# A change to a kernel

A Trainium2 kernel in raw Bass. Each change is traced through the code before it is run; then its result is given, and at the end why.

## The inputs

From the reference program:

~~~python
kernel_name = 'mk_adaln_ffn_d1_seqx_r4_8bed85'
~~~

The reference program's inputs, by name, type and shape:

~~~text
x: float32 [64, 64, 1024]
cond_128: float32 [64, 128]
fside_S_0: float32 [64]
L0_cond_weight: float32 [64, 16, 9]
L0_cond_c_weight: float32 [64, 128]
L0_ffn_gate: float32 [8, 16]
L0_ffn_kernel: float32 [1024, 1024]
L0_ffn_bias: float32 [1024]
L0_ffn_lora_A: float32 [16, 32, 1024]
L0_ffn_lora_B: float32 [16, 1024, 32]
L0_ffn_lora_A_shared: float32 [32, 1024]
L0_ffn_lora_B_shared: float32 [1024, 32]
~~~

## The kernel

This version passes the check below. Parts that the changes do not touch are left out, as marked.

~~~python
import numpy as np
import concourse.bass as bass
from concourse import mybir
from contextlib import ExitStack
F32 = mybir.dt.float32
F32R = mybir.dt.float32r
ALU = mybir.AluOpType
ACT = mybir.ActivationFunctionType
AX = mybir.AxisListType
P = 128
NS, C, L = 64, 64, 1024
D = 1024
G, CG, TAPS = 4, 16, 9
CD = 128
NL, R = 16, 32
NB = 8
SB = NS // NB
J = 8
CH, CL = 4, 4
MB = L // J + 1
HALO = TAPS // 2
KC = 8
R8, RQ = 8, R // 8
STACK = 3 * R
ROWS = STACK + 2
PAD = J - 1
WIN = 2 * J
XM = [0, 17, 33, 49, 66, 82, 98, 114, MB]
XC = len(XM) - 1
XH = 4
XSPLIT = XM[XH]
XLOAD = XSPLIT * J - HALO
# ... lines 33 to 45 stand in the diff
    ctx = ExitStack()
    with ctx:
        def sb(name, shape, dt=F32):
            return ctx.enter_context(nc.sbuf_tensor(name, shape, dt))
        def ps(name, shape):
            return ctx.enter_context(nc.psum_tensor(name, shape, F32))
        def sem(name):
            return ctx.enter_context(nc.semaphore(name))
        def early(*specs):
            with ExitStack() as own:
                return [own.enter_context(nc.sbuf_tensor(*s)) for s in specs]
        w_hi = sb("w_hi", [P, KC, D], F32R)
        w_raw, = early(("w_raw", [P, KC, D], F32))
        w_lo = sb("w_lo", [P, KC, D], F32R)
        y_hi0, y_lo0 = sb("y_hi0", [P, 2, KC, P], F32R), sb("y_lo0", [P, 2, KC, P], F32R)
        z_all, = early(("z_all", [C, WIN, CG, J], F32))
        as_st, bs_st, as_rep, bs_rep = early(("as_st", [P, KC, P], F32R), ("bs_st", [P, D], F32R),
                                             ("as_rep", [P, L], F32), ("bs_rep", [P, R, R], F32))
# ... lines 64 to 81 stand in the diff
            ("w_pad", [C, CG, PAD + TAPS + PAD], F32), ("cond_nat", [NS, CD], F32), ("cw_nat", [C, CD], F32),
            ("cond_t", [CD, NS], F32), ("cw_rep", [P, G, J, CG], F32), ("cbias", [1, C], F32),
            ("bias_rep", [1, G, J, CG], F32), ("ones", [1, NS], F32), ("gate_nat", [NB, NL], F32),
            ("gate_rep", [NB, NL, R8], F32), ("diag", [P, R8], F32))
# ... lines 86 to 93 stand in the diff
        spare = ps("spare", [P, 512])
        rank = ps("rank", [P, 512])
        ident_ready, halo_zero, pad_zero = sem("ident_ready"), sem("halo_zero"), sem("pad_zero")
        cw_in, cond_in, cbias_in, gate_in = sem("cw_in"), sem("cond_in"), sem("cbias_in"), sem("gate_in")
        as_in, bs_in, bias_in, bias_put = sem("as_in"), sem("bs_in"), sem("bias_in"), sem("bias_put")
        x_first = [sem(f"x_first{i}") for i in range(2)]
        kern_in = [sem(f"kern_in{ma}") for ma in range(4)]
        la_in, lb_in = [sem(f"la_in{q}") for q in range(RQ)], sem("lb_in")
        z_done, t_tr, thi_done, tlo_done = sem("z_done"), sem("t_tr"), sem("thi_done"), sem("tlo_done")
        cond_tr, cond_cp, cwrep_done, biasrep_done = sem("cond_tr"), sem("cond_cp"), sem("cwrep_done"), sem("biasrep_done")
        ctx_mm, ctx_done = sem("ctx_mm"), sem("ctx_done")
        gate_cp, gate_tr, diag_done, gmix_done = sem("gate_cp"), sem("gate_tr"), sem("diag_done"), sem("gmix_done")
        bs_turned, bs_hi, bs_lo = sem("bs_turned"), sem("bs_hi"), sem("bs_lo")
        as_hi, as_lo = sem("as_hi"), sem("as_lo")
        bias_split, ones_put = sem("bias_split"), sem("ones_put")
        w_mm, w_sum, whi_done, wlo_done = sem("w_mm"), sem("w_sum"), sem("whi_done"), sem("wlo_done")
# ... lines 110 to 116 stand in the diff
        ax_ready, ax_half, ax_summed = sem("ax_ready"), sem("ax_half"), sem("ax_summed")
        axhi_done, axlo_done = sem("axhi_done"), sem("axlo_done")
        tile_done, main_free = sem("tile_done"), sem("main_free")
        res_in = [sem(f"res_in{g}") for g in range(G)]
        stored = [sem(f"stored{g}") for g in range(G)]
# ... lines 122 to 142 stand in the diff
            at, end = ((0, XLOAD), (XLOAD, L))[half]
            for ch in chs:
                eng.dma_start(x_in[ch * 32:(ch + 1) * 32, :, HALO + at:HALO + end],
                              x_v[ch, 0:32, :, at:end]).then_inc(x_first[half], 16)
# ... lines 147 to 153 stand in the diff
        @block.sync
        def _(sp):
            sp.dma_start(cbias[:, :], cond_bias.rearrange("(a c) -> a c", a=1)).then_inc(cbias_in, 16)
# ... lines 157 to 183 left out
            def store(b, g):
                sp.wait_ge(main_free, b * G + (g + 1))
                put(b, g)
            def put(b, g):
                sp.dma_start(out_t[g, bass.ds(b * SB, SB)], res[:, g, :]).then_inc(stored[g], 16)
            sp.wait_ge(bs_hi, 1)
            sp.wait_ge(bs_lo, 1)
            load_res(0, 0)
# ... lines 192 to 198 stand in the diff
            for oh in range(2):
                for q, part in enumerate((be_hi, be_lo, be_hi)):
                    sp.dma_start(b_cur[q * R:(q + 1) * R, oh * 512:(oh + 1) * 512].bitcast(F32),
                                 part[oh * 64:oh * 64 + R, 0, :].bitcast(F32)).then_inc(b_first, 16)
            sp.wait_ge(be_hid, RQ)
            sp.wait_ge(be_lod, RQ)
            for i, part in enumerate((be_hi, be_lo)):
# ... lines 206 to 245 left out
            for h in range(2):
                sp.wait_ge(main_free, NB * G + h)
                half = slice(h * 512, (h + 1) * 512)
# ... lines 249 to 252 left out
        def _(pool):
            nc.gpsimd.memset(ident[:, :], 0.0).then_inc(ident_ready, 1)
            pool.wait_ge(ident_ready, 1)
            nc.gpsimd.affine_select(out=ident[:, :], in_=ident[:, :], compare_op=ALU.not_equal, fill=1.0,
                                    base=0, pattern=[[-1, P]], channel_multiplier=1).then_inc(ident_ready, 1)
            nc.gpsimd.memset(ones[:, :], 1.0).then_inc(biasrep_done, 1)
            pool.wait_ge(cbias_in, 16)
            nc.gpsimd.tensor_copy(bias_rep[:, :, :, :], cbias[:, :].rearrange("a (g c) -> a g c", g=G)
# ... lines 261 to 286 stand in the diff
                                        ALU.subtract).then_inc(wlo_done, 1)
# ... lines 288 to 294 stand in the diff
                                    ALU.subtract).then_inc(bias_split, 1)
            pool.wait_ge(bias_split, 2)
            w_low(0)
            w_low(1)
# ... lines 299 to 307 stand in the diff
                pool.wait_ge(be_hid, b4 + 1)
                nc.gpsimd.tensor_tensor(be_lo[:, b4, :], be_raw[:, b4, :], be_hi[:, b4, :].bitcast(F32),
                                        ALU.subtract).then_inc(be_lod, 1)
# ... lines 311 to 324 stand in the diff
            x_low(2, 0, 1)
            unit(0, 1)
            with pool.Fori(1, NB - 1) as b:
                unit(b, 0)
                unit(b, 1)
            unit(NB - 1, 0, low=False)
        @block.scalar
        def _(act):
# ... lines 333 to 339 left out
            nc.scalar.activation(cond_t[:, :], rank[:, 0:NS], ACT.Copy).then_inc(cond_cp, 1)
            for w in range(2):
                act.wait_ge(t_tr, w + 1)
# ... lines 343 to 371 stand in the diff
            def a_high(b):
                nc.scalar.activation(a_part(0), a_row(b), ACT.Copy).then_inc(ahi_done, 1)
            def ax_high(u):
                act.wait_ge(ax_ready, u + 1)
                nc.scalar.activation(ax_sum[:, :], rank[R:2 * R, 0:2 * P], ACT.Copy).then_inc(ax_half, 1)
# ... lines 377 to 399 stand in the diff
                nc.scalar.activation(be_hi[:, b4, :], be_raw[:, b4, :], ACT.Copy).then_inc(be_hid, 1)
# ... lines 401 to 410 stand in the diff
                    ax_high(u)
# ... lines 412 to 425 stand in the diff
            unit(0, 1, rank_first=False)
            with act.Fori(1, NB - 1) as b:
                unit(b, 0)
                unit(b, 1)
            unit(NB - 1, 0, low=False)
            unit(NB - 1, 1, y=False, low=False)
        @block.vector
        def _(dve):
            nc.vector.memset(w_pad[:, :, 0:PAD], 0.0).then_inc(pad_zero, 1)
# ... lines 435 to 440 stand in the diff
            dve.wait_ge(cw_in, 16)
            wide = PAD + TAPS + PAD
            nc.vector.tensor_copy(z_all[:, :, :, :], bass.AP(w_pad[:, :, :].tensor, 0, [[CG * wide, C], [1, WIN], [wide, CG], [1, J]])
                                  ).then_inc(z_done, 1)
            dve.wait_ge(cond_cp, 1)
            nc.vector.tensor_copy(cw_rep[:, :, :, :], rank[:, NS:NS + C].rearrange("p (g c) -> p g c", g=G)
# ... lines 447 to 452 stand in the diff
                                        part.bitcast(F32), ALU.subtract).then_inc(tlo_done, 1)
            def x_turn(b, c):
                m0, m1 = XM[c], XM[c + 1]
                blocks = x_in[:, :, :].rearrange("p c (m j) -> p m c j", j=J)[:, m0:m1]
                nc.vector.transpose(x_tr[:, m0:m1, :, :].rearrange("p m n g -> p m (n g)"), blocks).then_inc(xt_done, 1)
            def x_turns(b, c0, c1):
# ... lines 459 to 466 stand in the diff
                u = b * 2 + h
                t, mh = order[i]
                dve.wait_ge(conv_ready, u * CT + (i + 1))
                if not (first and i < 2):
                    dve.wait_ge(y_turned, u * CT + (i - 1))
                term = ctx_all[:, 2 * h + t, bass.ds(b * SB, SB)].unsqueeze(1).broadcast_to([P, 64, SB])
                nc.vector.tensor_tensor(y_add[:, i % 2, :].rearrange("p (m n) -> p m n", n=SB),
                                        conv[i % 2][:, :].rearrange("p (m n) -> p m n", n=SB),
                                        term, ALU.add).then_inc(conv_free, 1)
                if first and i >= 2:
                    dve.wait_ge(y0_lo, i - 1)
                elif not first and isinstance(u, int) and u == 1 and i < 2:
                    dve.wait_ge(y0_lo, i + 3)
                elif not first:
                    dve.wait_ge(ylo_done, u * CT + (i - 1 - CT))
# ... lines 482 to 487 stand in the diff
                nc.vector.tensor_tensor(y_part(y_lo, 0, t, mh), y_stage[:, i % 2, :],
# ... lines 489 to 495 stand in the diff
                dve.wait_ge(kern_in[k // 2], 64)
                dve.wait_ge(w_mm, m + 1)
                nc.vector.tensor_tensor(w_raw[:, k, half], w_bank(m), w_raw[:, k, half], ALU.add).then_inc(w_sum, 1)
            def a_turn(q):
                dve.wait_ge(a_mm, q + 1)
                nc.vector.transpose(a_eff[:, :, :, q * R8:(q + 1) * R8].rearrange("p (h b) k r -> p h k b r", h=2),
                                    a_out(q)).then_inc(a_done, 1)
            def b_turn(s):
                dve.wait_ge(b_mm, s + 1)
# ... lines 505 to 511 stand in the diff
            t_low(0)
            t_low(1)
            x_first_low(0)
            dve.wait_ge(ctx_mm, 1)
            nc.vector.tensor_copy(ctx_all[:, :, :], rank[:, 256:512].rearrange("p (g n) -> p g n", g=G)).then_inc(ctx_done, 1)
            dve.wait_ge(bs_in, 48)
            nc.vector.transpose(bs_t[0:STACK, :].rearrange("r (p o) -> r o p", p=R), bs_rep[0:STACK, :, :]).then_inc(bs_turned, 1)
            dve.wait_ge(diag_done, 1)
            dve.wait_ge(gate_tr, 1)
            nc.vector.tensor_tensor(gmix[:, :, :], diag[:, :].unsqueeze(1).broadcast_to([P, NB, R8]),
                                    spare[:, 0:NB].unsqueeze(2).broadcast_to([P, NB, R8]), ALU.mult).then_inc(gmix_done, 1)
# ... lines 523 to 528 stand in the diff
            y_first_low(1)
            dve.wait_ge(x_first[1], 64)
# ... lines 531 to 543 left out
            y_tile(0, 0, 2, FIRST, first=True)
            y_first_low(2)
            w_add(6)
            w_add(7)
            y_tile(0, 0, 3, FIRST, first=True)
# ... lines 549 to 554 stand in the diff
            w_add(11)
            b_turn(2)
            b_turn(3)
            nc.vector.memset(x_in[:, :, 0:HALO], 0.0).then_inc(halo_zero, 1)
            nc.vector.memset(x_in[:, :, HALO + L:], 0.0).then_inc(halo_zero, 1)
            for m in range(12, 16):
                w_add(m)
            nc.vector.memset(ax_st[STACK:ROWS, :].bitcast(F32), 1.0).then_inc(ones_put, 1)
            y_tile(0, 1, 0)
            y_tile(0, 1, 1)
            def ax_steps(u):
                dve.wait_ge(ax_half, u + 1)
                nc.vector.tensor_tensor(ax_sum[:, :], rank[0:R, 0:2 * P], ax_sum[:, :], ALU.add).then_inc(ax_summed, 1)
                dve.wait_ge(axhi_done, u * 2 + 2)
                nc.vector.tensor_tensor(ax_st[2 * R:STACK, :], ax_sum[:, :],
                                        ax_st[0:R, :].bitcast(F32), ALU.subtract).then_inc(axlo_done, 1)
            def finish(b, g):
# ... lines 572 to 593 stand in the diff
            y_tile(0, 1, 3)
# ... lines 595 to 601 stand in the diff
            unit(NB - 1, 0, turn=False)
            unit(NB - 1, 1, y=False)
            dve.wait_ge(res_in[G - 1], NB * 16)
            for h in range(2):
                half = slice(h * 512, (h + 1) * 512)
                dve.wait_ge(tile_done, NB * G + h)
                nc.vector.tensor_tensor(res[:, G - 1, half], main[1][:, half], res[:, G - 1, half],
                                        ALU.add).then_inc(main_free, 1)
        @block.tensor
        def _(pe):
            mm = nc.tensor.matmul
# ... lines 613 to 617 left out
            for w in range(2):
                for s in range(J):
                    last = nc.tensor.transpose(main[0][:, (w * J + s) * C:(w * J + s + 1) * C],
# ... lines 621 to 626 left out
            for g in range(G):
                cols = rank[:, 256 + g * NS:256 + (g + 1) * NS]
                mm(cols, cw_rep[:, g, :, :].rearrange("p j c -> p (j c)"), cond_t[:, :], start=True, stop=False)
                last = mm(cols, bias_rep[:, g, :, :].rearrange("a j c -> a (j c)"), ones[:, :], start=False, stop=True)
            last.then_inc(ctx_mm, 1)
            def convolve(b, h, i, order=ORDER, first=False):
                u = b * 2 + h
                t, mh = order[i]
# ... lines 635 to 641 stand in the diff
                for lhs, rhs in ((t_hi, x_hi), (t_hi, x_lo), (t_lo, x_hi)):
                    if first and rhs is x_lo:
                        pe.wait_ge((x0_lo, x0_pool)[t], mh + 1)
# ... lines 645 to 659 stand in the diff
                else:
                    pe.wait_ge(w_sum, m - 1)
                mm(w_bank(m), as_st[0:STACK, m // 2, :], bs_st[0:STACK, (m % 2) * 512:(m % 2 + 1) * 512],
                   start=True, stop=True).then_inc(w_mm, 1)
            def mix_a(q):
                pe.wait_ge(la_in[q], 16)
                if q < 2:
                    pe.wait_ge(gmix_done, 1)
# ... lines 668 to 678 stand in the diff
                    pe.wait_ge(conv_free, CT)
                    pe.wait_ge(lb_in, 16)
                else:
                    pe.wait_ge(b_turned, s - 1)
                for oh in range(2):
                    last = mm(conv[s % 2][oh * 64:(oh + 1) * 64, :], gmix[:, :, :].rearrange("p b r -> p (b r)"),
                              lb[:, oh, s * 512:(s + 1) * 512], start=True, stop=True)
                last.then_inc(b_mm, 1)
# ... lines 687 to 692 left out
            def lowrank(t, halves=(0, 1)):
                for n in halves:
                    last = mm(main[t][:, n * 512:(n + 1) * 512], ax_st[0:ROWS, t * P:(t + 1) * P],
                              b_half(n), start=False, stop=True)
                last.then_inc(tile_done, 1)
            def with_a(h):
                for k in range(KC):
                    lhs = a_cur[:, k, :, :].rearrange("p a r -> p (a r)")
                    for y in (y_hi, y_lo):
                        last = mm(rank[0:2 * R, 0:2 * P], lhs, y[h][:, :, k, :],
# ... lines 703 to 720 left out
            def chunk(k, tiles=(0, 1)):
                if 0 in tiles:
                    pe.wait_ge(y0_lo, 2 if k < 4 else 4)
# ... lines 724 to 729 stand in the diff
            convolve(0, 0, 2, FIRST, first=True)
            merge(6)
            merge(7)
            chunk(1)
            convolve(0, 0, 3, FIRST, first=True)
# ... lines 735 to 767 left out
            def unit(b, h, y=True, final=False, late=False):
                u = b * 2 + h
                nb, nh = (b, 1) if h == 0 else (b + 1, 0)
                pe.wait_ge(ylo_done, u * CT - 2)
                pe.wait_ge(main_free, u * 2 - 1)
                for k in range(4):
                    dense(h, 0, k)
                pe.wait_ge(ylo_done, u * CT)
                pe.wait_ge(acur_done, b + 1)
# ... lines 777 to 793 stand in the diff
                        for k in range(KC):
                            dense(h, 1, k, (n,))
                        lowrank(1, (n,))
                    return
# ... lines 798 to 809 stand in the diff
            with pe.Fori(1, NB - 1) as b:
                unit(b, 0)
                unit(b, 1)
            unit(NB - 1, 0)
            unit(NB - 1, 1, y=False, final=True)
# ... lines 815 to 829 left out
~~~

## The check

Each version is built for the chip and then run in the instruction-level simulator with its race detector on. The run must end, and the outputs must be finite and agree with the reference within bounds. A version can fail by a data race, a semaphore race, a deadlock, NaN or inf, wrong values, a read of memory that it has not written, or a refusal by the build. The simulator fills memory that was never written with NaN and refuses most reads of bytes that still belong to an earlier tile.

## Change 1, to the kernel above

~~~diff
--- before.py
+++ after.py
@@ -33,13 +33,16 @@
 FIRST = ((0, 0), (1, 0), (0, 1), (1, 1))
 ORDER = ((0, 0), (0, 1), (1, 0), (1, 1))
 CT = 4
+NP = MB // 2
+FT = 6
+SUM, EVEN, ODD = range(3)
 def adaln_ffn(nc, x, cond, cond_bias, conv_w, cond_w, gate, kern, bias,
               lora_a, lora_b, lora_as, lora_bs, out):
     b_scratch = nc.dram_tensor("b_scratch", [2, NB, R, D], F32, kind="Internal").ap()
     x_v = x.rearrange("n (g ch cl) l -> ch (n g) cl l", g=G, ch=CH)
     x_t = x.rearrange("n (g co) l -> g n co l", g=G)
     out_t = out.rearrange("n (g co) l -> g n co l", g=G)
-    kern_v = kern.rearrange("(ma mm jh jl) d -> ma jh mm (jl d)", ma=4, mm=32, jh=4)
+    kern_v = kern.rearrange("(i m e h l) d -> i e h m (l d)", i=2, m=32, e=2, h=4)
     la_v = lora_a.rearrange("n (r q) l -> (n r) q l", q=RQ)
     lb_v = lora_b.rearrange("n (o8 ol) r -> (n o8) (ol r)", o8=R8)
     bias_v = bias.rearrange("(o8 oh ol) -> oh o8 ol", o8=R8, oh=2)
@@ -64,18 +67,20 @@
         y_hi1, y_lo1 = sb("y_hi1", [P, 2, KC, P], F32R), sb("y_lo1", [P, 2, KC, P], F32R)
         bs_t, bias_nat, bias_hi, bias_lo = early(("bs_t", [P, D], F32), ("bias_nat", [16, 64], F32),
                                                  ("bias_hi", [16, 64], F32R), ("bias_lo", [16, 64], F32R))
+        _, t01_raw = early(("res_front3", [P, 2, D], F32), ("t01_raw", [P, G, J, CG], F32))
         _, be_raw = early(("res_front", [P, 2, D], F32), ("be_raw", [P, RQ, 512], F32))
         _, be_lo = early(("res_front2", [P, 2, D], F32), ("be_lo", [P, RQ, 512], F32R))
         res = sb("res", [P, G, D])
         la, = early(("la", [P, RQ, L], F32))
-        be_hi = sb("be_hi", [P, RQ, 512], F32R)
+        be_hi, = early(("be_hi", [P, RQ, 512], F32R))
+        xd_hi, xd_lo = sb("xd_hi", [P, 2, NP, SB], F32R), sb("xd_lo", [P, 2, NP, SB], F32R)
         ax_st, ax_sum = sb("ax_st", [P, 2 * P], F32R), sb("ax_sum", [R, 2 * P])
         a_cur = sb("a_cur", [P, KC, 2, R], F32R)
-        sb("front_rest", [P, D])
+        t01_hi, t01_lo = sb("t01_hi", [P, G, J, CG], F32R), sb("t01_lo", [P, G, J, CG], F32R)
         lb, = early(("lb", [P, 2, 2048], F32))
         x_in = sb("x_in", [P, CL, L + 2 * HALO])
-        x_tr = sb("x_tr", [P, MB, SB, G])
-        x_hi, x_lo = sb("x_hi", [P, 2, MB, SB], F32R), sb("x_lo", [P, 2, MB, SB], F32R)
+        x_tr = sb("x_tr", [P, MB + 1, SB, G])
+        x_hi, x_lo = sb("x_hi", [P, 2, 2, NP + 1, SB], F32R), sb("x_lo", [P, 2, 2, NP + 1, SB], F32R)
         t_hi, t_lo = sb("t_hi", [P, G, WIN, CG], F32R), sb("t_lo", [P, G, WIN, CG], F32R)
         y_add, y_stage = sb("y_add", [P, 2, 512]), sb("y_stage", [P, 2, 512])
         (w_pad, cond_nat, cw_nat, cond_t, cw_rep, cbias, bias_rep, ones, gate_nat, gate_rep, diag) = early(
@@ -86,8 +91,8 @@
         a_eff = sb("a_eff", [P, NB, KC, R])
         b_cur = sb("b_cur", [P, D], F32R)
         ctx_all = sb("ctx_all", [P, G, NS])
-        ident = sb("ident", [P, P])
-        gmix = sb("gmix", [P, NB, R8])
+        ident, gmix = early(("ident", [P, P], F32), ("gmix", [P, NB, R8], F32))
+        xd = sb("xd", [P, NP, SB])
         y_hi, y_lo = (y_hi0, y_hi1), (y_lo0, y_lo1)
         main = [ps(f"main{i}", [P, D]) for i in range(2)]
         conv = [ps(f"conv{i}", [P, 512]) for i in range(2)]
@@ -110,7 +115,8 @@
         a_mm, a_done, b_mm, b_turned = sem("a_mm"), sem("a_done"), sem("b_mm"), sem("b_turned")
         be_hid, be_lod, be_out, b_first = sem("be_hid"), sem("be_lod"), sem("be_out"), sem("b_first")
         x0_hi, x0_lo, x0_pool, y0_lo = sem("x0_hi"), sem("x0_lo"), sem("x0_pool"), sem("y0_lo")
-        x_loaded, xt_done, xhi_done, xlo_done = sem("x_loaded"), sem("xt_done"), sem("xhi_done"), sem("xlo_done")
+        t01_copied, t01_sum, t01_split = sem("t01_copied"), sem("t01_sum"), sem("t01_split")
+        x_loaded, xt_done, xd_done, xhi_done, xlo_done = sem("x_loaded"), sem("xt_done"), sem("xd_done"), sem("xhi_done"), sem("xlo_done")
         conv_ready, conv_free = sem("conv_ready"), sem("conv_free")
         y_turned, yhi_done, ylo_done = sem("y_turned"), sem("yhi_done"), sem("ylo_done")
         ahi_done, acur_done, b_loaded = sem("ahi_done"), sem("acur_done"), sem("b_loaded")
@@ -122,21 +128,33 @@
         block = ctx.enter_context(nc.Block())
         def y_part(y, h, t, mh):
             return y[h][:, t, 4 * mh:4 * mh + 4, :].rearrange("p k s -> p (k s)")
+        def y_parity(y, h, t, e):
+            return y[h][:, t].rearrange("p (i e l) s -> p e i (l s)", i=2, e=2)[:, e]
+        def y_staged(e):
+            return y_stage[:, e, :].rearrange("p (i f) -> p i f", i=2)
+        def x_raw(g, i0=0, i1=NP + 1):
+            return x_tr[:, 2 * i0:2 * i1, :, g].rearrange("p (i e) n -> p e i n", e=2)
+        def x_block(e, i0, g):
+            return x_tr[:, 2 * i0 + e:2 * i0 + e + 2 * NP - 1:2, :, g]
+        def x_half(half):
+            return ((0, XSPLIT // 2), (XSPLIT // 2, NP + 1))[half]
         def x_part(t, half):
-            m0, m1 = ((0, XSPLIT), (XSPLIT, MB))[half]
-            return t[:, m0:m1, :]
+            i0, i1 = x_half(half)
+            return t[:, :, i0:i1, :]
         def a_row(b):
             return a_eff[:, bass.ds(b, 1), :, :].rearrange("p a k (q r) -> p (a k) q r", q=RQ)
         def a_part(i):
             return a_cur[:, :, i, :].rearrange("p k (r q) -> p k q r", q=RQ)
         def b_half(n):
             return b_cur[0:ROWS, :].rearrange("p (oh o8 ol) -> p o8 oh ol", oh=2, o8=R8)[:, 4 * n:4 * n + 4]
-        def ordered(t, jl):
-            return t.rearrange("p (q l) (h m) -> p q l h m", l=2, h=4)[:, :, jl]
-        def natural(t, jl):
-            return t.rearrange("p (q m h l) -> p q h m l", m=32, h=4, l=2)[:, :, :, :, jl]
+        def ordered(t, i, jl):
+            return t.rearrange("p (i e l) (h m) -> p i e l h m", i=2, e=2, h=4)[:, i, :, jl]
+        def natural(t, i, jl):
+            return t.rearrange("p (i m e h l) -> p i e h m l", i=2, m=32, e=2, h=4)[:, i, :, :, :, jl]
         def w_bank(m):
             return (spare, rank)[m % 2][:, :]
+        def f_bank(part):
+            return (conv[0], conv[1], spare)[part][:, :]
         def a_out(q):
             return main[1][:, (q % 2) * 512:(q % 2 + 1) * 512].rearrange("p (b k m) -> p b k m", b=2, m=32)
         def load_first(eng, half, chs):
@@ -147,7 +165,7 @@
         def load_w(eng, ma):
             for jh in range(4):
                 eng.dma_start(w_raw[jh * 32:(jh + 1) * 32, 2 * ma:2 * ma + 2, :].rearrange("m j d -> m (j d)"),
-                              kern_v[ma, jh]).then_inc(kern_in[ma], 16)
+                              kern_v[ma // 2, ma % 2, jh]).then_inc(kern_in[ma], 16)
         def load_shared(eng, q):
             eng.dma_start(as_rep[q * R:(q + 1) * R, :], lora_as).then_inc(as_in, 16)
             eng.dma_start(bs_rep[q * R:(q + 1) * R, :, :], lora_bs.rearrange("(p o) r -> p o r", p=R)).then_inc(bs_in, 16)
@@ -192,7 +210,7 @@
             sp.wait_ge(bias_put, 32)
             load_res(0, 1)
             sp.wait_ge(b_mm, RQ)
-            sp.wait_ge(halo_zero, 4)
+            sp.wait_ge(halo_zero, 5)
             load_x(1)
             sp.wait_ge(be_hid, 1)
             sp.wait_ge(be_lod, 1)
@@ -261,26 +279,38 @@
                                   .unsqueeze(2).broadcast_to([1, G, J, CG])).then_inc(biasrep_done, 1)
             def x_first_low(half):
                 pool.wait_ge(x0_hi, 2 * half + 2)
-                nc.gpsimd.tensor_tensor(x_part(x_lo[:, 1], half), x_part(x_tr[:, :, :, 1], half),
+                nc.gpsimd.tensor_tensor(x_part(x_lo[:, 1], half), x_raw(1, *x_half(half)),
                                         x_part(x_hi[:, 1], half).bitcast(F32), ALU.subtract).then_inc(x0_pool, 1)
             x_first_low(0)
             pool.wait_ge(x0_pool, 1)
-            for jl in range(2):
-                pool.wait_ge(as_hi, jl + 1)
-                nc.gpsimd.tensor_tensor(ordered(as_st[2 * R:STACK], jl), natural(as_rep[2 * R:STACK, :], jl),
-                                        ordered(as_st[2 * R:STACK], jl).bitcast(F32), ALU.subtract).then_inc(as_lo, 1)
+            for n in range(4):
+                i, jl = n // 2, n % 2
+                pool.wait_ge(as_hi, n + 1)
+                nc.gpsimd.tensor_tensor(ordered(as_st[2 * R:STACK], i, jl), natural(as_rep[2 * R:STACK, :], i, jl),
+                                        ordered(as_st[2 * R:STACK], i, jl).bitcast(F32), ALU.subtract).then_inc(as_lo, 1)
             pool.wait_ge(bs_hi, 1)
             nc.gpsimd.tensor_tensor(bs_st[R:2 * R, :], bs_t[R:2 * R, :], bs_st[R:2 * R, :].bitcast(F32),
                                     ALU.subtract).then_inc(bs_lo, 1)
-            def x_low(u, h, t, count=1):
-                pool.wait_ge(xhi_done, u * 2 + (t + 1))
-                nc.gpsimd.tensor_tensor(x_lo[:, t], x_tr[:, :, :, 2 * h + t], x_hi[:, t].bitcast(F32),
-                                        ALU.subtract).then_inc(xlo_done, count)
-            def y_low(u, h, i, order=ORDER):
-                t, mh = order[i]
+            def x_low_second(t):
+                pool.wait_ge(xhi_done, t + 1)
+                nc.gpsimd.tensor_tensor(x_lo[:, t], x_raw(2 + t), x_hi[:, t].bitcast(F32),
+                                        ALU.subtract).then_inc(xlo_done, 1)
+            def x_low(u, h, t):
+                pool.wait_ge(xhi_done, u * 4 + (2 * t - 5))
+                nc.gpsimd.tensor_tensor(xd_lo[:, t], xd[:, :, :], xd_hi[:, t].bitcast(F32), ALU.subtract).then_inc(xlo_done, 1)
+                pool.wait_ge(xhi_done, u * 4 + (2 * t - 4))
+                nc.gpsimd.tensor_tensor(x_lo[:, t, :, 0:NP], x_raw(2 * h + t, 0, NP), x_hi[:, t, :, 0:NP].bitcast(F32),
+                                        ALU.subtract).then_inc(xlo_done, 1)
+            def y_low_second(i):
+                t, mh = ORDER[i]
+                pool.wait_ge(yhi_done, CT + i + 1)
+                nc.gpsimd.tensor_tensor(y_part(y_lo, 1, t, mh), y_stage[:, i % 2, :],
+                                        y_part(y_hi, 1, t, mh).bitcast(F32), ALU.subtract).then_inc(ylo_done, 1)
+            def y_low(u, h, i):
+                t, e = i // 2, i % 2
                 pool.wait_ge(yhi_done, u * CT + (i + 1))
-                nc.gpsimd.tensor_tensor(y_part(y_lo, h, t, mh), y_stage[:, i % 2, :],
-                                        y_part(y_hi, h, t, mh).bitcast(F32), ALU.subtract).then_inc(ylo_done, 1)
+                nc.gpsimd.tensor_tensor(y_parity(y_lo, h, t, e), y_staged(e),
+                                        y_parity(y_hi, h, t, e).bitcast(F32), ALU.subtract).then_inc(ylo_done, 1)
             def w_low(k):
                 pool.wait_ge(whi_done, k + 1)
                 nc.gpsimd.tensor_tensor(w_lo[:, k, :], w_raw[:, k, :], w_hi[:, k, :].bitcast(F32),
@@ -288,7 +318,7 @@
             def a_low(b):
                 pool.wait_ge(ahi_done, b + 1)
                 nc.gpsimd.tensor_tensor(a_part(1), a_row(b), a_part(0).bitcast(F32), ALU.subtract).then_inc(acur_done, 1)
-            pool.wait_ge(as_lo, 2)
+            pool.wait_ge(as_lo, 4)
             pool.wait_ge(bs_lo, 1)
             pool.wait_ge(bias_split, 1)
             nc.gpsimd.tensor_tensor(bias_lo[:, :], bias_nat[:, :], bias_hi[:, :].bitcast(F32),
@@ -299,9 +329,9 @@
             x_first_low(1)
             w_low(2)
             w_low(3)
-            x_low(1, 1, 0, count=3)
+            x_low_second(0)
             w_low(4)
-            x_low(1, 1, 1)
+            x_low_second(1)
             a_low(0)
             w_low(5)
             for b4 in range(RQ):
@@ -311,14 +341,15 @@
             w_low(6)
             w_low(7)
             for i in range(CT):
-                y_low(1, 1, i)
+                y_low_second(i)
             def unit(b, h, y=True, low=True):
                 u = b * 2 + h
                 if y:
-                    for i in range(CT):
-                        y_low(u + 1, 1 - h, i)
-                        if low and i >= 2:
-                            x_low(u + 2, h, i - 2)
+                    for t in range(2):
+                        y_low(u + 1, 1 - h, 2 * t)
+                        y_low(u + 1, 1 - h, 2 * t + 1)
+                        if low:
+                            x_low(u + 2, h, t)
                 if low and h == 1:
                     a_low(b + 1)
             x_low(2, 0, 0)
@@ -343,29 +374,44 @@
                 nc.scalar.activation(t_hi[:, :, w * J:(w + 1) * J, :].rearrange("p g s c -> p s g c"),
                                      main[0][:, w * 512:(w + 1) * 512].rearrange("p (s g c) -> p s g c", s=J, g=G),
                                      ACT.Copy).then_inc(thi_done, 1)
+            nc.scalar.activation(t01_raw[:, :, :, :].rearrange("p g s c -> p s g c"),
+                                 main[0][:, 512:1024].rearrange("p (s g c) -> p s g c", s=J, g=G), ACT.Copy).then_inc(t01_copied, 1)
             act.wait_ge(gate_in, 16)
             nc.scalar.activation(gate_rep[:, :, :], gate_nat[:, :].unsqueeze(2).broadcast_to([NB, NL, R8]),
                                  ACT.Copy).then_inc(gate_cp, 1)
             def x_first_high(half):
                 act.wait_ge(xt_done, (half + 1) * XH)
                 for t in range(2):
-                    nc.scalar.activation(x_part(x_hi[:, t], half), x_part(x_tr[:, :, :, t], half), ACT.Copy).then_inc(x0_hi, 1)
+                    nc.scalar.activation(x_part(x_hi[:, t], half), x_raw(t, *x_half(half)), ACT.Copy).then_inc(x0_hi, 1)
             x_first_high(0)
             act.wait_ge(as_in, 48)
-            for jl in range(2):
-                nc.scalar.activation(ordered(as_st[0:STACK], jl), natural(as_rep[0:STACK, :], jl),
+            for n in range(4):
+                i, jl = n // 2, n % 2
+                nc.scalar.activation(ordered(as_st[0:STACK], i, jl), natural(as_rep[0:STACK, :], i, jl),
                                      ACT.Copy).then_inc(as_hi, 1)
             act.wait_ge(bs_turned, 1)
             nc.scalar.activation(bs_st[0:STACK, :], bs_t[0:STACK, :], ACT.Copy).then_inc(bs_hi, 1)
             act.wait_ge(bias_in, 32)
             nc.scalar.activation(bias_hi[:, :], bias_nat[:, :], ACT.Copy).then_inc(bias_split, 1)
-            def y_high(u, h, i, order=ORDER):
+            def y_high_first(u, i, order):
                 t, mh = order[i]
+                act.wait_ge(y_turned, u * CT + i + 1)
+                nc.scalar.activation(y_part(y_hi, u, t, mh), y_stage[:, i % 2, :], ACT.Copy).then_inc(yhi_done, 1)
+            def y_high(u, h, i):
+                t, e = i // 2, i % 2
                 act.wait_ge(y_turned, u * CT + (i + 1))
-                nc.scalar.activation(y_part(y_hi, h, t, mh), y_stage[:, i % 2, :], ACT.Copy).then_inc(yhi_done, 1)
+                nc.scalar.activation(y_parity(y_hi, h, t, e), y_staged(e), ACT.Copy).then_inc(yhi_done, 1)
             def x_high(u, h, t):
-                act.wait_ge(conv_ready, u * CT + (2 * t + 2 - CT))
-                nc.scalar.activation(x_hi[:, t], x_tr[:, :, :, 2 * h + t], ACT.Copy).then_inc(xhi_done, 1)
+                if isinstance(u, int) and u == 2:
+                    act.wait_ge(conv_ready, 2 * CT)
+                    act.wait_ge(b_first, 96)
+                    act.wait_ge(be_out, 128)
+                else:
+                    act.wait_ge(conv_ready, u * FT + (3 * t - 7))
+                act.wait_ge(xd_done, u * 4 + (2 * t - 7))
+                nc.scalar.activation(xd_hi[:, t], xd[:, :, :], ACT.Copy).then_inc(xhi_done, 1)
+                act.wait_ge(xd_done, u * 4 + (2 * t - 6))
+                nc.scalar.activation(x_hi[:, t, :, 0:NP], x_raw(2 * h + t, 0, NP), ACT.Copy).then_inc(xhi_done, 1)
             def w_high(k):
                 act.wait_ge(w_sum, 2 * k + 2)
                 nc.scalar.activation(w_hi[:, k, :], w_raw[:, k, :], ACT.Copy).then_inc(whi_done, 1)
@@ -377,23 +423,26 @@
                 act.wait_ge(ax_summed, u + 1)
                 for q in range(2):
                     nc.scalar.activation(ax_st[q * R:(q + 1) * R, :], ax_sum[:, :], ACT.Copy).then_inc(axhi_done, 1)
-            def x_high_first(t, count):
+            def x_high_second(t):
                 act.wait_ge(conv_ready, t + 3)
-                nc.scalar.activation(x_hi[:, t], x_tr[:, :, :, 2 + t], ACT.Copy).then_inc(xhi_done, count)
-            y_high(0, 0, 0, FIRST)
-            y_high(0, 0, 1, FIRST)
+                nc.scalar.activation(x_hi[:, t], x_raw(2 + t), ACT.Copy).then_inc(xhi_done, 1)
+            y_high_first(0, 0, FIRST)
+            y_high_first(0, 1, FIRST)
             w_high(0)
             w_high(1)
             x_first_high(1)
             w_high(2)
             act.wait_ge(a_done, RQ)
             a_high(0)
-            y_high(0, 0, 2, FIRST)
+            act.wait_ge(a_mm, RQ)
+            act.wait_ge(t01_sum, 1)
+            nc.scalar.activation(t01_hi[:, :, :, :], t01_raw[:, :, :, :], ACT.Copy).then_inc(t01_split, 1)
+            y_high_first(0, 2, FIRST)
             w_high(3)
-            x_high_first(0, 3)
-            y_high(0, 0, 3, FIRST)
+            x_high_second(0)
+            y_high_first(0, 3, FIRST)
             w_high(4)
-            x_high_first(1, 1)
+            x_high_second(1)
             w_high(5)
             act.wait_ge(b_turned, RQ)
             for b4 in range(RQ):
@@ -401,10 +450,10 @@
             w_high(6)
             w_high(7)
             act.wait_ge(w_mm, 2 * KC)
-            y_high(1, 1, 0)
-            y_high(1, 1, 1)
+            y_high_first(1, 0, ORDER)
+            y_high_first(1, 1, ORDER)
             ax_high(0)
-            y_high(1, 1, 2)
+            y_high_first(1, 2, ORDER)
             def unit(b, h, y=True, low=True, rank_first=True):
                 u = b * 2 + h
                 if rank_first:
@@ -412,14 +461,12 @@
                 if low and h == 1:
                     a_high(b + 1)
                 if y:
-                    for i in range(CT):
-                        y_high(u + 1, 1 - h, i)
-                        if low and i >= 2:
-                            if h == 0 and i == 2:
-                                act.wait_ge(xt_done, b * XC + 2 * XC)
-                            x_high(u + 2, h, i - 2)
-            y_high(1, 1, 3)
-            act.wait_ge(xt_done, 2 * XC)
+                    for t in range(2):
+                        y_high(u + 1, 1 - h, 2 * t)
+                        y_high(u + 1, 1 - h, 2 * t + 1)
+                        if low:
+                            x_high(u + 2, h, t)
+            y_high_first(1, 3, ORDER)
             x_high(2, 0, 0)
             ax_high(1)
             x_high(2, 0, 1)
@@ -435,6 +482,7 @@
             nc.vector.memset(w_pad[:, :, PAD + TAPS:], 0.0).then_inc(pad_zero, 1)
             nc.vector.memset(x_in[:, :, 0:HALO], 0.0).then_inc(halo_zero, 1)
             nc.vector.memset(x_in[:, :, HALO + L:], 0.0).then_inc(halo_zero, 1)
+            nc.vector.memset(x_tr[:, MB:, :, :], 0.0).then_inc(halo_zero, 1)
             dve.wait_ge(ident_ready, 2)
             nc.vector.tensor_reduce(diag[:, :], ident[:, :].rearrange("p (n r) -> p r n", r=R8), AX.X, ALU.add).then_inc(diag_done, 1)
             dve.wait_ge(pad_zero, 2)
@@ -447,6 +495,8 @@
                                   .unsqueeze(2).broadcast_to([P, G, J, CG])).then_inc(cwrep_done, 1)
             def t_low(w):
                 dve.wait_ge(thi_done, w + 1)
+                if w == 1:
+                    dve.wait_ge(t01_copied, 1)
                 part = t_hi[:, :, w * J:(w + 1) * J, :].rearrange("p g s c -> p s g c")
                 nc.vector.tensor_tensor(t_lo[:, :, w * J:(w + 1) * J, :].rearrange("p g s c -> p s g c"),
                                         main[0][:, w * 512:(w + 1) * 512].rearrange("p (s g c) -> p s g c", s=J, g=G),
@@ -459,8 +509,8 @@
                 if c0 == 0:
                     dve.wait_ge(x_loaded, b * 64)
                     if isinstance(b, int) and b == 1:
-                        dve.wait_ge(halo_zero, 4)
-                    dve.wait_ge(xlo_done, b * 4)
+                        dve.wait_ge(halo_zero, 5)
+                    dve.wait_ge(xlo_done, b * 8 - 6)
                 for c in range(c0, c1):
                     x_turn(b, c)
             def y_tile(b, h, i, order=ORDER, first=False):
@@ -482,6 +532,30 @@
                 dve.wait_ge(conv_free, u * CT + (i + 1))
                 nc.vector.transpose(y_stage[:, i % 2, :].rearrange("p (a l n c) -> p a n l c", a=2, l=2, n=SB),
                                     y_add[:, i % 2, :].rearrange("p (a m n) -> p a n m", a=2, n=SB)).then_inc(y_turned, 1)
+            def x_diff(u, b, h, t):
+                g = 2 * h + t
+                dve.wait_ge(xt_done, b * XC + XC)
+                dve.wait_ge(xlo_done, u * 4 + (2 * t - 7))
+                nc.vector.tensor_tensor(xd[:, :, :], x_block(0, 1, g), x_block(1, 0, g), ALU.subtract).then_inc(xd_done, 1)
+                dve.wait_ge(xd_done, u * 4 + (2 * t - 7))
+                nc.vector.tensor_tensor(x_block(0, 0, g), x_block(0, 0, g), x_block(1, 0, g), ALU.subtract).then_inc(xd_done, 1)
+            def y_pair(b, h, t):
+                u = b * 2 + h
+                at = 3 * t - 4
+                term = ctx_all[:, 2 * h + t, bass.ds(b * SB, SB)].unsqueeze(1).broadcast_to([P, NP, SB])
+                dve.wait_ge(conv_ready, u * FT + (at + 1))
+                dve.wait_ge(y_turned, u * CT + 2 * t)
+                nc.vector.tensor_tensor(y_add[:, 1, :].rearrange("p (m n) -> p m n", n=SB),
+                                        f_bank(SUM).rearrange("p (m n) -> p m n", n=SB), term, ALU.add).then_inc(conv_free, 1)
+                for e, part in enumerate((EVEN, ODD)):
+                    dve.wait_ge(conv_ready, u * FT + (at + 2 + e))
+                    dve.wait_ge(conv_free, u * FT + (at + 1 + e))
+                    nc.vector.tensor_tensor(y_add[:, e, :], f_bank(part), y_add[:, 1, :], ALU.add).then_inc(conv_free, 1)
+                for e in range(2):
+                    dve.wait_ge(conv_free, u * FT + (at + 2 + e))
+                    dve.wait_ge(ylo_done, u * CT + (2 * t + e - 5))
+                    nc.vector.transpose(y_stage[:, e, :].rearrange("p (a l n c) -> p a n l c", a=2, l=2, n=SB),
+                                        y_add[:, e, :].rearrange("p (a m n) -> p a n m", a=2, n=SB)).then_inc(y_turned, 1)
             def y_first_low(i):
                 t, mh = FIRST[i]
                 dve.wait_ge(yhi_done, i + 1)
@@ -489,7 +563,7 @@
                                         y_part(y_hi, 0, t, mh).bitcast(F32), ALU.subtract).then_inc(y0_lo, 1)
             def x_first_low(half):
                 dve.wait_ge(x0_hi, 2 * half + 1)
-                nc.vector.tensor_tensor(x_part(x_lo[:, 0], half), x_part(x_tr[:, :, :, 0], half),
+                nc.vector.tensor_tensor(x_part(x_lo[:, 0], half), x_raw(0, *x_half(half)),
                                         x_part(x_hi[:, 0], half).bitcast(F32), ALU.subtract).then_inc(x0_lo, 1)
             def w_add(m):
                 k, half = m // 2, slice((m % 2) * 512, (m % 2 + 1) * 512)
@@ -505,7 +579,7 @@
                 nc.vector.transpose(
                     be_raw[:, :, :].rearrange("p b (o i) -> p i b o", o=R8)[:, s * 16:(s + 1) * 16],
                     conv[s % 2][:, :].rearrange("p (i r) -> p i r", r=R)).then_inc(b_turned, 1)
-            dve.wait_ge(halo_zero, 2)
+            dve.wait_ge(halo_zero, 3)
             dve.wait_ge(x_first[0], 64)
             for c in range(XH):
                 x_turn(0, c)
@@ -523,6 +597,9 @@
             dve.wait_ge(ctx_done, 1)
             y_tile(0, 0, 0, FIRST, first=True)
             y_tile(0, 0, 1, FIRST, first=True)
+            nc.vector.tensor_tensor(t01_raw[:, :, :, :].rearrange("p g s c -> p s g c"),
+                                    main[0][:, 0:512].rearrange("p (s g c) -> p s g c", s=J, g=G),
+                                    t01_raw[:, :, :, :].rearrange("p g s c -> p s g c"), ALU.add).then_inc(t01_sum, 1)
             w_add(0)
             w_add(1)
             y_first_low(0)
@@ -549,6 +626,10 @@
             w_add(8)
             w_add(9)
             y_first_low(3)
+            dve.wait_ge(t01_split, 1)
+            nc.vector.tensor_tensor(t01_lo[:, :, :, :], t01_raw[:, :, :, :], t01_hi[:, :, :, :].bitcast(F32),
+                                    ALU.subtract).then_inc(t01_split, 1)
+            dve.wait_ge(t01_split, 2)
             b_turn(0)
             b_turn(1)
             w_add(10)
@@ -572,22 +653,23 @@
                 dve.wait_ge(tile_done, b * G + (g + 1))
                 dve.wait_ge(res_in[g], b * 16 + 16)
                 nc.vector.tensor_tensor(res[:, g, :], main[g % 2][:, :], res[:, g, :], ALU.add).then_inc(main_free, 1)
-            def unit(b, h, y=True, turn=True):
+            def unit(b, h, y=True, turn=True, begun=False):
                 u = b * 2 + h
-                ax_steps(u)
                 nb, nh = (b, 1) if h == 0 else (b + 1, 0)
+                if not begun:
+                    ax_steps(u)
                 if y:
-                    y_tile(nb, nh, 0)
+                    y_pair(nb, nh, 0)
                 if turn and h == 0:
-                    x_turns(b + 1, 0, 4)
+                    x_turns(b + 1, 0, XC)
+                finish(b, 2 * h)
+                if turn:
+                    x_diff(u + 2, b + 1, h, 0)
                 if y:
-                    y_tile(nb, nh, 1)
-                if turn and h == 0:
-                    x_turns(b + 1, 4, XC)
-                finish(b, 2 * h)
+                    y_pair(nb, nh, 1)
+                if turn:
+                    x_diff(u + 2, b + 1, h, 1)
                 if y:
-                    y_tile(nb, nh, 2)
-                    y_tile(nb, nh, 3)
                     finish(b, 2 * h + 1)
             ax_steps(0)
             y_tile(0, 1, 2)
@@ -595,7 +677,10 @@
             finish(0, 0)
             finish(0, 1)
             x_turns(1, 0, XC)
-            unit(0, 1)
+            x_diff(2, 1, 0, 0)
+            ax_steps(1)
+            x_diff(2, 1, 0, 1)
+            unit(0, 1, begun=True)
             with dve.Fori(1, NB - 1) as b:
                 unit(b, 0)
                 unit(b, 1)
@@ -635,7 +720,7 @@
                 if first:
                     pe.wait_ge(x0_hi, 2 * mh + (t + 1))
                 else:
-                    pe.wait_ge(xlo_done, u * 2 + (t + 1))
+                    pe.wait_ge(xlo_done, t + 1)
                 if not (first and i < 2):
                     pe.wait_ge(conv_free, u * CT + (i - 1))
                 n = 0
@@ -645,15 +730,37 @@
                     if first and lhs is t_lo:
                         pe.wait_ge(tlo_done, 2)
                     for w in range(2):
-                        rows = slice(mh * 64 + w, mh * 64 + w + 64)
                         at = J - J * w
-                        last = mm(conv[i % 2][:, :], lhs[:, 2 * h + t, at:at + J, :].rearrange("p s c -> p (s c)"),
-                                  rhs[:, t, rows, :].rearrange("p m n -> p (m n)"), start=n == 0, stop=n == 5)
-                        n += 1
+                        for e in range(2):
+                            i0 = mh * 32 + (e + w) // 2
+                            last = mm(conv[i % 2][:, e * 256:(e + 1) * 256],
+                                      lhs[:, 2 * h + t, at:at + J, :].rearrange("p s c -> p (s c)"),
+                                      rhs[:, t, (e + w) % 2, i0:i0 + 32, :].rearrange("p m n -> p (m n)"),
+                                      start=n == 0, stop=n == 11)
+                            n += 1
                 last.then_inc(conv_ready, 1)
+            def fast(b, h, t):
+                u = b * 2 + h
+                g = 2 * h + t
+                taps = [(tt[:, g, at:at + J, :].rearrange("p s c -> p (s c)"), tl[:, g, at:at + J, :].rearrange("p s c -> p (s c)"))
+                        for tt, tl, at in ((t01_hi, t01_lo, 0), (t_hi, t_lo, J), (t_hi, t_lo, 0))]
+                blocks = [tuple(v.rearrange("p m n -> p (m n)") for v in pair)
+                          for pair in ((x_hi[:, t, 1, 0:NP, :], x_lo[:, t, 1, 0:NP, :]),
+                                       (x_hi[:, t, 0, 0:NP, :], x_lo[:, t, 0, 0:NP, :]), (xd_hi[:, t], xd_lo[:, t]))]
+                pe.wait_ge(xlo_done, u * 4 + (2 * t - 4))
+                if isinstance(u, int) and u == 2 and t == 0:
+                    pe.wait_ge(conv_free, 2 * CT)
+                    pe.wait_ge(t01_split, 2)
+                for part in (SUM, EVEN, ODD):
+                    if not (isinstance(u, int) and u == 2 and t == 0):
+                        pe.wait_ge(conv_free, u * FT + (3 * t - 6 + part))
+                    (t_h, t_l), (x_h, x_l) = taps[part], blocks[part]
+                    mm(f_bank(part), t_h, x_h, start=True, stop=False)
+                    mm(f_bank(part), t_h, x_l, start=False, stop=False)
+                    mm(f_bank(part), t_l, x_h, start=False, stop=True).then_inc(conv_ready, 1)
             def merge(m):
                 if m < 2:
-                    pe.wait_ge(as_lo, 2)
+                    pe.wait_ge(as_lo, 4)
                     pe.wait_ge(bs_lo, 1)
                     pe.wait_ge(gmix_done, 1)
                     pe.wait_ge(ctx_done, 1)
@@ -668,11 +775,12 @@
                 else:
                     pe.wait_ge(a_done, q - 1)
                 for bh in range(2):
-                    for jh in range(4):
-                        last = mm(a_out(q)[jh * 32:(jh + 1) * 32, bh].rearrange("p k m -> p (k m)"),
-                                  gmix[:, bh * 4:bh * 4 + 4, :].rearrange("p b r -> p (b r)"),
-                                  la[:, q, :].rearrange("p (a m h l) -> p a l m h", a=4, m=32, h=4)[:, :, :, :, jh],
-                                  start=True, stop=True)
+                    for i in range(2):
+                        for jh in range(4):
+                            last = mm(a_out(q)[jh * 32:(jh + 1) * 32, bh, 4 * i:4 * i + 4].rearrange("p k m -> p (k m)"),
+                                      gmix[:, bh * 4:bh * 4 + 4, :].rearrange("p b r -> p (b r)"),
+                                      la[:, q, :].rearrange("p (i m e h l) -> p i e l m h", i=2, m=32, e=2, h=4)[:, i, :, :, :, jh],
+                                      start=True, stop=True)
                 last.then_inc(a_mm, 1)
             def mix_b(s):
                 if s < 2:
@@ -724,6 +832,7 @@
                     pe.wait_ge(wlo_done, k + 1)
                 for t in tiles:
                     dense(0, t, k)
+            pe.wait_ge(t01_sum, 1)
             chunk(0, (0,))
             pe.wait_ge(a_done, RQ)
             chunk(0, (1,))
@@ -777,17 +886,13 @@
                 pe.wait_ge(ax_summed, u)
                 with_a(h)
                 if y and not late:
-                    convolve(nb, nh, 0)
+                    fast(nb, nh, 0)
                 for k in range(4, KC):
                     dense(h, 0, k)
-                if y and late:
-                    convolve(nb, nh, 0)
                 pe.wait_ge(axlo_done, u + 1)
                 if not (isinstance(b, int) and b == 0):
                     pe.wait_ge(b_loaded, b * 48)
                 lowrank(0)
-                if y:
-                    convolve(nb, nh, 1)
                 pe.wait_ge(main_free, u * 2)
                 if final:
                     for n in range(2):
@@ -798,12 +903,12 @@
                 for k in range(3):
                     dense(h, 1, k)
                 if y:
-                    convolve(nb, nh, 2)
-                for k in range(3, 6):
+                    fast(nb, nh, 0 if late else 1)
+                for k in range(3, 5):
                     dense(h, 1, k)
-                if y:
-                    convolve(nb, nh, 3)
-                for k in range(6, KC):
+                if y and late:
+                    fast(nb, nh, 1)
+                for k in range(5, KC):
                     dense(h, 1, k)
                 lowrank(1)
             unit(0, 1, late=True)
~~~

### Trace

1. Hunks in order.
   - Constants NP=64, FT=6 and part names; `kern_v` regrouped.
   - SBUF: `t01_raw` early; `be_hi` made early; `xd_hi/xd_lo` and `t01_hi/t01_lo` new; `x_tr` gains a row; `x_hi/x_lo` become parity-split; `ident/gmix` early under `xd`.
   - Semaphores `t01_copied`, `t01_sum`, `t01_split`, `xd_done`.
   - View helpers; `load_w` index; SP `halo_zero` 5.
   - Pool: four `as_lo` steps, new `x_low`, `y_low`.
   - Act: `t01` copy and split, new `x_high`, `y_high`.
   - DVE: row memset, `x_diff`, `y_pair`, unit order.
   - PE: `convolve` with 12 matmuls, `fast`, `mix_a` views, `t01_sum` wait, unit order.

2. Space, in bytes. w_hi+w_lo 65536; four y 32768 (98304); res 16384 (114688); the region of `la` holds xd_hi+xd_lo 8192, ax_st 1024, ax_sum 1024, a_cur 2048, t01 pair 4096 = 16384 (131072); x_in 16512; x_tr 130·32·4=16640; x_hi+x_lo 2·8320=16640 (180864); t pair 8192; y_add, y_stage 8192 (197248); a_eff 8192; b_cur 4096; ctx_all 1024; xd 2048. Total 212608. The Trainium skill's SBUF page leaves about 208 KiB = 212992. It fits by about 200. The small early group is 7968, under a_eff's 8192.

3. Aliases. Does `t01_hi` overwrite live `la`? It lies on la's last 4096 bytes; act waits `a_mm, RQ` first, and `t01_lo` follows `t01_split` 1. `t01_raw` sits 8192 bytes into res, on `be_raw`; bs_t and the bias tiles end at 4864. DVE waits `t01_split, 2` before `b_turn(0)`, covering the act read and its own. `xd_hi/xd_lo` cover exactly `be_hi`: act waits `b_first, 96` and `be_out, 128`. The `be_out` stores are left out; 128 would be eight DMAs. `xd` covers ident and gmix; DVE has already waited `b_mm` 4 in `b_turn(3)`, the last printed gmix read.

4. T0+T1. main[0] columns 512:1024 are window positions 8..15 (T0), 0:512 are T1. Could act and DVE read one bank together? `t_low(1)` waits `t01_copied, 1`; `t_low(0)` is in the other bank. DVE then adds columns 0:512, with one PSUM input. PE's overwriting chunk is held by `pe.wait_ge(t01_sum, 1)`. A cycle? DVE reaches the sum after conv tiles 0 and 1, which `chunk` already needed through `y0_lo` 2. None.

5. Algebra. y[2i]=T0X[2i]+T1X[2i+1], y[2i+1]=T0X[2i+1]+T1X[2i+2]. SUM is (T0+T1)X[2i+1]; EVEN is T0(X[2i]−X[2i+1]); ODD is T1(X[2i+2]−X[2i+1]). `x_block(0,1,g)` is slice 2:129:2, 64 blocks; `x_block(1,0,g)` is 1:128:2; `x_block(0,0,g)` is 0:127:2. `xd` is taken before the in-place subtraction, with an `xd_done` wait between. Taps at 0 of t01, J, 0 match. The signs are right.

6. Layout. In `convolve`, column e·256+i·8+n is block mh·64+2i+e; rhs parity (e+w)%2, start mh·32+(e+w)//2, at most 33:65 of 65. After the transpose k = 4mh+2e+l. `y_parity` gives k=(i,e,l) with i from a. `kern_v` row (i m e h l) lands at k=2·ma+l, ma=2i+e. `ordered/natural` and `mix_a` (`4*i:4*i+4`, e,l,m) use the same order. All agree. x_half (0,33),(33,65) reads x_tr 0:66 and 66:130; row 129 is written by the memset, and DVE waits `halo_zero, 3` before any turn. Total 5 matches the waits.

7. Accumulation. Only n=0 has start; n=1 writes the other 256 columns without it. The PSUM page says the first clears the bits of the whole bank on written quadrants, so n=1 overwrites and later ones add. In `mix_a` every product is alone with start. Correct.

8. conv counts. u=0,1 give 8. At u=2,t=0 DVE waits `conv_ready` 9,10,11 and `conv_free` 9,10, then transposes at 10 and 11. PE for t=1 waits 9,10,11. At u=3,t=0: ready 15, PE free 12,13,14. At u=15,t=1 the base is 89, ready 90, PE free 87. Exact each time. Is y_add[1] overwritten while EVEN reads it? ODD waits for EVEN's `conv_free`. y_turned u·4+2t closes reuse of y_add. `spare` at u=2 was last read by `w_add(14)`; `chunk` waits `wlo_done`, through whi and w_sum.

9. x counts. xlo: 2 from the second half, then four per u. x_diff waits u·4+2t−7: (2,1) is 3, the previous xd_lo; (3,0) is 5; (15,1) is 55. xhi waits for x_low: (2,0) 3,4; (3,0) 7,8. `fast` waits 4, 6, 8. x_high reuse: conv_ready (3,0)=11, end of pair (2,0). x_turns(b) waits 8b−6: b=1 2, b=2 10 = 2+8, all of u=3's lows. They close.

10. y counts. Before u=2 ylo is 4; transpose (2,0,e=0) waits 3, the last reader of y_stage[0]; e=1 waits 4. `dense(h,0,·)` waits u·4−2, so both parities of t=0 are present. Act's writes to y[1−h] follow `y_turned`, behind PE's fast, which is issued after the previous unit's reads; matmuls complete in program order.

11. Deadlock at the seam. DVE: turns(1), x_diff(2,0) (xlo 1), ax_steps(1), x_diff(2,1), y_pair(1,0,0). Act: x_high(2,0,0), ax_high(1), x_high(2,0,1). x_diff(2,1) needs Pool's xd_lo 3, available. ax_high needs PE `with_a`, which comes before PE's fast in the late unit. PE's fast needs xlo 4 and free 8, both available. finish(0,2) needs lowrank(0), issued before fast. In the loop, y_pair(·,1) needs y_low 0 and 1, which Pool issues before x_low; x_high(·,0) needs x_diff(·,0), issued before y_pair(·,1). No cycle. At the end, unit(7,0) has no turns and act and Pool have low=False; u=15's x was prepared in unit(6,1).

12. Operands: Pool touches no PSUM, each DVE add has one PSUM input, each output is one bank, free dims number at most three. Nothing fails in the printed code. The riskiest access is act's first write of `xd_hi` over `be_hi`, closed by `act.wait_ge(be_out, 128)` with `b_first, 96`; the tight space sum comes next. The forecast is a pass.

Verdict before the run: it passes the check (chance of passing: 84 in 100).

### Result

The version deadlocked.

~~~text
DeadlockException: Deadlock detected!
simulate(): machine quiescent with 5 timeline(s) still parked — deadlock:
  The program has branches, so an instruction said to be still to come may never run.
  Core 0: DVE is stuck at I-1298 (EventSemaphore, just before kernel.py:539): xt_done (Sem163) is 64 and must be >= 72. Everything found on this core that adds to it has run; DVE I-1078 (StreamTranspose, kernel.py:507) is the last in program order.
  Core 0: PL is stuck at I-2539 (EventSemaphore, just after kernel.py:312): barrier_Pool_Activation_PE_DVE_SP_gather (Sem96) is 2 and must be >= 4. SP I-2536 (Drain) would add 1, but comes 5 instructions after I-292, where SP is stuck; 1 more instruction would add to it.
  Core 0: PE is stuck at I-2533 (EventSemaphore, just after kernel.py:803): barrier_Pool_Activation_PE_DVE_SP_release (Sem97) is 0 and must be >= 1. PL I-2540 (EventSemaphore) would add 4, but comes 1 instruction after I-2539, where PL is stuck.
  Core 0: ACT is stuck at I-2531 (EventSemaphore, just after kernel.py:425): barrier_Pool_Activation_PE_DVE_SP_release (Sem97) is 0 and must be >= 1. PL I-2540 (EventSemaphore) would add 4, but comes 1 instruction after I-2539, where PL is stuck.
  Core 0: SP is stuck at I-292 (DMACopy, kernel.py:267): main_free (Sem181) is 31 and must be >= 32. DVE I-1309 (TensorTensor, kernel.py:693) would add 1, but comes 7 instructions after I-1298, where DVE is stuck; 1 more instruction would add to it.
~~~

## Trying a fix

The message puts DVE at a wait for `xt_done` >= 72 with 64 reached. XC is 8, and eight passes of turns give 64. `x_diff` waits `b * XC + XC`, which is 72 only for b = 8, a block beyond the last one. The call is `x_diff(u + 2, b + 1, h, 0)` in DVE's `unit(NB - 1, 1, y=False)`: `turn` keeps its default True there. Before the change `turn` acted only together with `h == 0`; the new `if turn:` lines before `x_diff` act for h = 1 too. SP's wait for `main_free` 32 and the end barrier follow from it. A repair has to keep this last unit from preparing a further x block. The call site is the place, since `unit(b, 1)` in the loop must still prepare its block. Pool and Act already pass `low=False` or omit the call.

~~~diff
--- before.py
+++ after.py
@@ -686,5 +686,5 @@
                 unit(b, 1)
             unit(NB - 1, 0, turn=False)
-            unit(NB - 1, 1, y=False)
+            unit(NB - 1, 1, y=False, turn=False)
             dve.wait_ge(res_in[G - 1], NB * 16)
             for h in range(2):
~~~

With `turn=False` the last DVE unit runs only `ax_steps(15)` and `finish(7, 2)`, which brings `main_free` to 31; the two closing half adds bring it to 32 and 33, the counts SP waits for. No other wait counts on the removed `xd_done` steps, and no space changes. The run had reached this tail, so earlier races would likely have shown. The remaining risk is wrong values, compared only after the run ends. Chance of passing: 93 in 100.

The patched version passed the check.

The run confirms the fault and the cure: with `turn=False` the last unit no longer traces `x_diff`, every wait is met, and the values agree with the reference; the patched version was not run on a chip. No part of the change is given up, since no later unit would use those differences. A guard inside `unit` on the block number would be another place to mend.

## Why change 1 failed

The rule comes from the code: a wait for more than all the increments of the program together never ends. Before the change the default `turn=True` was harmless in this call, because the test `h == 0` stood beside it both times `turn` was read. A chip would hang in the same place, since the wait is an instruction of the program.

The trace in hindsight. Step 11 stopped short. Its sentence "At the end, unit(7,0) has no turns and act and Pool have low=False" is true of the calls it names, but it closes the last trip with one DVE call and two other engines, and never visits DVE's `unit(NB - 1, 1, y=False)`, a line that the change leaves as it was. It took the end of the DVE program to be as guarded as the others.

Step 9 ran its counts only to u = 15, whose `xlo_done` value 55 is right; its "They close" does not hold for the call after that. Following the calls puts u = 15, b = 7, h = 1 into the new `unit` and gives `x_diff(17, 8, 1, 0)`. Past `xt_done`, it would also have asked `xlo_done` for 61, while 2 + 14·4 = 58 is all that the second half and the low steps for u = 2 to 15 give.

Step 12's "Nothing fails in the printed code" is therefore false. Its "free dims number at most three" is false too: the `y_stage` view `p a n l c` in `y_pair` has four, a form that `y_tile` already used. It has no part in this failure, and the patched version passes with it.

To carry over. When a change puts new work under an existing default flag without the test that stood beside it, expand every call of that function, the last one included, and compare each new wait with the total of increments.
